# A change to a kernel

A Trainium2 kernel in raw Bass. Each change is traced through the code before it is run; then its result is given, and at the end why.

## The inputs

From the reference program:

~~~python
kernel_name = 'mk_gnn_resnorm_d1_gnn_r8_697fc6'
~~~

The reference program's inputs, by name, type and shape:

~~~text
x: float32 [6250, 256]
src: int32 [100000]
dst: int32 [100000]
L0_gnn_Wq: float32 [256, 256]
L0_gnn_bq: float32 [256]
L0_gnn_Wk: float32 [256, 256]
L0_gnn_bk: float32 [256]
L0_gnn_Wv: float32 [256, 256]
L0_gnn_bv: float32 [256]
L0_gnn_Wp: float32 [256, 256]
L0_gnn_bp: float32 [256]
L0_gnn_ln_g: float32 [256]
L0_gnn_ln_b: float32 [256]
L0_gnn_W1: float32 [1024, 256]
L0_gnn_b1: float32 [1024]
L0_gnn_W2: float32 [256, 1024]
L0_gnn_b2: float32 [256]
~~~

## The kernel

This version passes the check below. Parts that the changes do not touch are left out, as marked.

~~~python
import concourse.bass as bass
from concourse import mybir
from contextlib import ExitStack
P = 128
C, H = 256, 8
HD = C // H
HIDDEN = 4 * C
KC = C // P
FC = HIDDEN // P
ACC = C + H
TILES = 4
SLOTS = 8
HALF_TURN = SLOTS // 2
HALF = 16
WIN = 32
WINDOW_STARTS = (0, 10, 25, 41)
AHEAD = 3
# ... lines 18 to 28 left out
SB = 2 * P
# ... lines 30 to 42 left out
def configure(nodes, edges):
    global NODES, EDGES, BATCHES, PAIRS, TURNS, HALVES, EDGE_COLS, FULL_TILES, REST
# ... lines 45 to 47 left out
    HALVES = -(-edges // (P * HALF))
    BATCHES = HALVES * HALF // TILES
    PAIRS = BATCHES // 2
    TURNS = -(-(BATCHES + 3) // SLOTS)
# ... lines 52 to 56 left out
    X_TILES += [divmod(2 * p + 5, SLOTS) + (X_TILE,) for p in range(X_ODD)]
    X_TILES += [(turn, X_SLOT, X_TILE) for turn in range(TURNS) if x_turn(turn)]
    EDGE_COLS = BATCHES * TILES
# ... lines 60 to 65 left out
    SUPERBLOCKS = -(-nodes // SB)
# ... lines 67 to 91 left out
def gnn_program(nc, xT, x, x_src, w_qkvT, b_kv, wpT, b_rows, ln_gb, w1T, b1, w2T, edge_src, edge_dst, edge_dstT,
# ... lines 93 to 96 left out
    q_dram = nc.dram_tensor("q_rows", [Q_UNITS * SB, C], f32).ap()
    agg_dram = nc.dram_tensor("agg_rows", [ROWS, ACC], f32).ap()
    ctx, early = ExitStack(), ExitStack()
    with ctx:
        def sb(name, shape, dt=f32, stack=ctx):
            return stack.enter_context(nc.sbuf_tensor(name, shape, dt))
        def sem(name):
            return ctx.enter_context(nc.semaphore(name))
# ... lines 105 to 137 left out
        onehotT = sb("onehotT", [P, 4, 2 * P])
        onehot = sb("onehot", [P, 4, PAIR_TILES, WIN])
        qwin = sb("qwin", [P, 4, C])
# ... lines 141 to 175 left out
        kv = sb("kv", [P, SLOTS, TILES, 2 * C])
# ... lines 177 to 180 left out
        quad = ctx.enter_context(nc.psum_tensor("quad", [P, 4, 512], f32))
        bank4 = ctx.enter_context(nc.psum_tensor("bank4", [P, 512], f32))
        bank5 = ctx.enter_context(nc.psum_tensor("bank5", [P, 512], f32))
        bank6 = ctx.enter_context(nc.psum_tensor("bank6", [P, 512], f32))
        bank7 = ctx.enter_context(nc.psum_tensor("bank7", [P, 512], f32))
# ... lines 186 to 222 left out
        s_kv = [sem(f"kv_in{t}") for t in range(SLOTS)]
# ... lines 224 to 234 left out
        s_qe = sem("q_rows_ready")
        s_prod = sem("prod_ready")
        s_score = sem("score_ready")
        s_clip = sem("clipped_ready")
        s_exp = sem("exp_ready")
        s_ev = sem("weighted_ready")
# ... lines 241 to 267 left out
        f_ev = sem("ffn1_biased")
        f_gelu = sem("gelu_done")
        f_tail = sem("last_gelus_done")
        f_f2 = sem("ffn2_done")
        f_z = sem("z_ready")
        f_out = sem("y_out_ready")
        f_st = sem("out_stored")
        g_turn = sem("general_tiles_done")
        g_src = sem("general_sources_in")
        g_dst = sem("general_destinations_in")
        g_q = sem("general_window_q_in")
        g_kv = [sem(f"general_kv_in{i}") for i in range(HALF)]
        g_win = sem("general_window_ready")
        g_loc = sem("general_dloc_ready")
        g_oh = sem("general_onehot_ready")
        g_ohT = sem("general_onehot_transposed")
        g_ohTc = sem("general_onehotT_copied")
        g_qe = sem("general_q_rows_ready")
        g_prod = sem("general_prod_ready")
        g_score = sem("general_score_ready")
        g_clip = sem("general_clipped_ready")
        g_exp = sem("general_exp_ready")
        g_ev = sem("general_weighted_ready")
        g_acc = sem("general_tile_summed")
        g_st = sem("general_sums_stored")
        g_in = sem("general_node_rows_in")
        g_node = sem("general_node_steps")
        g_out = sem("general_out_stored")
        s_gate_pool = sem("gate_pool")
        s_gate_dve = sem("gate_dve")
        s_gate_pe = sem("gate_pe")
        s_gate_sp = sem("gate_sp")
        block = ctx.enter_context(nc.Block())
        def weight_part(t):
            return (slice(t, t + 1), slice(C, 3 * C)) if t < KC else (slice(0, KC), slice(0, C))
        early_x = [xq_sb[:], wvT[:].rearrange("p (k n) -> p k n", k=KC)]
        early_q = [q_next[:], y_out[:]]
        def x_rows(k):
            if k >= X_EARLY:
                return xg[:, k - X_EARLY]
            return hid[:, k] if k < FC else z[:, k - FC]
        def exists(n, count):
            return 0 <= n < count if isinstance(n, int) else True
        def turns(eng, body):
            for turn in range(LOOP_FROM):
                body(turn, turn // 2, turn % 2)
            if LOOPED:
                with eng.Fori(LOOP_FROM // 2, LOOP_FROM // 2 + LOOPED) as r:
                    body(2 * r, r, 0)
                    body(2 * r + 1, r, 1)
            for turn in range(LOOP_FROM + 2 * LOOPED, TURNS):
                body(turn, turn // 2, turn % 2)
        def gathered(n):
            if not isinstance(n, int) or n < SLOTS:
                return TILES
            return sum((n // 2 * PAIR_TILES + 2 * t + n % 2) * P < EDGES for t in range(TILES))
        def moments_done(turn):
            return turn + max(turn - 2, 0) if isinstance(turn, int) else 2 * turn - 2
        def pairs_needed(s):
            return min(4 * s + 3, PAIRS) if isinstance(s, int) else 4 * s + 3
        def general_tiles(eng, window_start=None, group_start=None, tile=None, window_end=None):
            with eng.Fori(0, WINDOWS) as w:
                if window_start:
                    window_start(w)
                with eng.Fori(0, HALVES) as g:
                    if group_start:
                        group_start(w * HALVES + g, g)
                    for i in range(HALF if tile else 0):
                        tile((w * HALVES + g) * HALF + i, w * HALVES + g, i)
                if window_end:
                    window_end(w)
        def general_nodes(eng, body):
            body(0)
            with eng.Fori(1, SUPERBLOCKS) as s:
                body(s)
        def on_general(eng, path):
            eng.wait_ge(s_flag, 1)
            flag = eng.value_load(general_flag[0:1, 0:1], min_val=0, max_val=1)
            with eng.If(flag > 0):
                path()
        def gather_rows(rows, index):
            return nc.gpsimd.indirect_dma_start(
                out=rows, out_offset=None, in_=kv_dram,
                in_offset=bass.IndirectOffsetOnAxis(ap=index, axis=0))
        def guard_den():
            return nc.vector.tensor_scalar(den[:], agg_in[:, :, C:ACC], 1e-30, None, ALU.max)
        def invert_den():
            return nc.vector.reciprocal(rden[:], den[:])
        def divide_sums():
            return nc.vector.tensor_tensor(wv[:].rearrange("p a (h d) -> p a h d", d=HD),
                                           agg_in[:, :, 0:C].rearrange("p a (h d) -> p a h d", d=HD),
                                           rden[:].unsqueeze(3).broadcast_to([P, 2, H, HD]), ALU.mult)
        def wv_transposes(bank=bank6):
            for a in range(2):
                for k in range(KC):
                    last = nc.tensor.transpose(bank[:, (a * KC + k) * P:(a * KC + k + 1) * P],
                                               wv[:, a, k * P:(k + 1) * P], ident[:])
            return last
        def copy_wvT(bank=bank6):
            return nc.scalar.activation(wvT[:], bank[:], ACT.Copy)
        def bias_matmul(rows, col):
            cols = slice(col, col + rows.shape[1])
            nc.tensor.matmul(rows, one_rows[:], bias_rows[:, cols], start=True, stop=False)
        def out_projection():
            bias_matmul(bank6[:], 0)
            for a in range(2):
                for k in range(KC):
                    last = nc.tensor.matmul(bank6[:, a * C:(a + 1) * C],
                                            wvT[:, (a * KC + k) * P:(a * KC + k + 1) * P],
                                            wp_sb[:, k * C:(k + 1) * C], start=False, stop=(a == 1 and k == KC - 1))
            return last
# ... lines 379 to 382 left out
        def h_transposes():
            for k in range(KC):
                for a in range(2):
                    last = nc.tensor.transpose(bank7[:, k * SB + a * P:k * SB + (a + 1) * P],
                                               hn[:, a, k * P:(k + 1) * P], ident[:])
            return last
        def scale_hT():
            for k in range(KC):
                last = nc.scalar.activation(hT[:, k], bank7[:, k * SB:(k + 1) * SB], ACT.Identity,
                                            scale=lngb_sb[:, k, 0:1], bias=lngb_sb[:, k, 1:2])
            return last
        def ffn1_pair(pair, bank=bank7):
            for j in range(2):
                f = 2 * pair + j
                for k in range(KC):
                    last = nc.tensor.matmul(bank[:, j * SB:(j + 1) * SB],
                                            w1_sb[:, k * HIDDEN + f * P:k * HIDDEN + (f + 1) * P],
                                            hT[:, k], start=(k == 0), stop=(k == KC - 1))
            return last
        def bias_pair(pair, bank=bank7):
            for j in range(2):
                f = 2 * pair + j
                last = nc.scalar.activation(hid[:, f], bank[:, j * SB:(j + 1) * SB], ACT.Identity,
                                            bias=b1_sb[:, f:f + 1])
            return last
        def gelu_hidden(fs=range(FC)):
            return nc.scalar.activation(hid[:, fs.start:fs.stop], hid[:, fs.start:fs.stop], ACT.Gelu)
        def ffn2_part(fs, bank=bank6):
            if fs[0] == 0:
                bias_matmul(bank[:], 2 * C)
            for f in fs:
                for a in range(2):
                    last = nc.tensor.matmul(bank[:, a * C:(a + 1) * C], hid[:, f, a * P:(a + 1) * P],
                                            w2_sb[:, f * C:(f + 1) * C], start=False,
                                            stop=(a == 1 and f == FC - 1))
            return last
        def output_sum(bank=bank6):
            return nc.vector.tensor_tensor(z[:], bank[:].rearrange("p (a c) -> p a c", c=C), xx[:], ALU.add)
        def moments(tiles, step):
            rows = [(i, x2[:, i] if i < 2 else z[:, i - 2]) for i in range(tiles.start, tiles.stop)]
            step(*[nc.vector.bn_stats(stats[:, i], v) for i, v in rows])
            nc.vector.sem_inc(s_gate_dve, 1)
            step(*[nc.vector.bn_aggr(mv[:, i], stats[:, i]) for i, v in rows])
        def inverse_roots(tiles, step):
            y, v, half, r, t, shift = (root[:, tiles, c:c + 1] for c in range(6))
            step(nc.vector.tensor_scalar(v, mv[:, tiles, 1:2], EPS, None, ALU.add))
            step(nc.vector.tensor_scalar(half, v, -0.5, None, ALU.mult),
                 nc.vector.tensor_scalar(t.bitcast(i32), v.bitcast(i32), 1, None, ALU.logical_shift_right))
            step(nc.vector.tensor_scalar(y.bitcast(i32), t.bitcast(i32), -1.0, ROOT_MAGIC, ALU.mult, ALU.add))
            step(nc.vector.tensor_tensor(t, y, y, ALU.mult))
            step(nc.vector.tensor_tensor(t, t, half, ALU.mult))
            step(nc.vector.scalar_tensor_tensor(y, t, 1.5, y, ALU.add, ALU.mult))
            step(nc.vector.tensor_tensor(t, y, y, ALU.mult))
            step(nc.vector.tensor_tensor(r, t, v, ALU.mult))
            step(nc.vector.tensor_scalar(t, r, 0.375, -1.25, ALU.mult, ALU.add))
            step(nc.vector.tensor_tensor(t, t, r, ALU.mult))
            step(nc.vector.scalar_tensor_tensor(y, t, 1.875, y, ALU.add, ALU.mult))
            step(nc.vector.scalar_tensor_tensor(shift, mv[:, tiles, 0:1], -1.0, y, ALU.mult, ALU.mult))
        def scale_rows(to, rows, first, tiles=range(2)):
            for a in tiles:
                last = nc.scalar.activation(to[:, a], rows[:, a], ACT.Identity, scale=root[:, first + a, 0:1],
                                            bias=root[:, first + a, 5:6])
            return last
        def norm_rows(to, rows, first):
            for a in range(2):
                last = nc.vector.tensor_scalar(to[:, a], rows[:, a], mv[:, first + a, 0:1],
                                               root[:, first + a, 0:1], ALU.subtract, ALU.mult)
            return last
        def node_rows(s, dram, rows):
            if isinstance(s, int) and s == 0:
                return dram[0:FIRST_ROWS, :], rows[0:FIRST_ROWS, 0]
            return dram[bass.ds((s - 1) * SB + FIRST_ROWS, SB), :].rearrange("(a p) n -> p a n", p=P), rows[:]
        def load_sums(s):
            stored, rows = node_rows(s, agg_dram, agg_in)
            return nc.sync.dma_start(rows, stored)
        def load_x(s, x_rows=x_in):
            stored, rows = node_rows(s, x, x_rows)
            return nc.sync.dma_start(rows, stored)
        def store_out(s):
            stored, rows = node_rows(s, out, y_out)
            return nc.sync.dma_start(stored, rows)
        F2_PARTS = ((0, 1, 2), (3, 4, 5), (6, 7))
        @block.sync
        def _(sp):
            def load_weight(t):
                ks, cols = weight_part(t)
                sp.dma_start(wqkv_in[:, ks, cols], w_qkvT.rearrange("(k p) n -> p k n", p=P)[:, ks, cols])\
# ... lines 470 to 476 left out
            def load_destination_rows(turn, t):
                cols = bass.ds(turn * (SLOTS * P) + t * (HALF_TURN * P), HALF_TURN * P)
                sp.dma_start(dst_rows[:, t], edge_dstT[:, cols]).then_inc(s_drow[t], 16)
# ... lines 480 to 513 left out
            def load_q_windows(p, slot):
# ... lines 515 to 517 left out
                for i in range(TILES):
                    sp.dma_start(qwin[WIN * i:WIN * (i + 1), slot], q_dram[bass.ds(base + WINDOW_STARTS[i], WIN), :])\
# ... lines 520 to 551 left out
            def load_weights(turn, i):
# ... lines 553 to 558 left out
                if (turn, i) in ((1, 3), (1, 5)):
                    fs = slice((i // 4) * FC // 2 * P, (i // 4 + 1) * FC // 2 * P)
# ... lines 561 to 587 left out
            def edges(turn, r, parity):
                for i in range(SLOTS):
                    n = SLOTS * turn + i
# ... lines 591 to 593 left out
                    elif i == 0 and isinstance(turn, int) and turn > 0:
# ... lines 595 to 624 left out
            last = SUPERBLOCKS - 1
            load_node_sums(last)
            for s in range(max(TURNS - 4, 0), SUPERBLOCKS - 1):
                store_nodes(s)
            for a in range(2):
                sp.wait_ge(f_out, SUPERBLOCKS + a)
                first = (last - 1) * SB + FIRST_ROWS + a * P
                sp.dma_start(out[first:first + P, :], y_out[:, a]).then_inc(f_st, 16)
            sp.wait_ge(f_st, 16 * (SUPERBLOCKS + 1))
            def general():
                sp.sem_inc(g_turn, 1)
                def window(w):
                    sp.wait_ge(g_turn, w * (HALVES * HALF) + 1)
                    sp.sem_inc(s_gate_sp, 1)
                    sp.dma_start(qwin[:, 0], q_dram[bass.ds(w * P, P), :]).then_inc(g_q, 16)
# ... lines 640 to 648 left out
                    sp.wait_ge(g_st, 16 * (w + 1))
                    sp.sem_inc(s_gate_sp, 1)
                general_tiles(sp, window_start=window, group_start=group, window_end=store)
                def nodes(s):
                    if exists(s - 1, SUPERBLOCKS):
                        sp.wait_ge(g_out, 16 * s)
                        sp.sem_inc(s_gate_sp, 1)
                    load_sums(s).then_inc(g_in, 16)
                    load_x(s).then_inc(g_in, 16)
                    sp.wait_ge(g_node, GENERAL_STEPS * (s + 1))
                    sp.sem_inc(s_gate_sp, 1)
                    store_out(s).then_inc(g_out, 16)
                general_nodes(sp, nodes)
                sp.wait_ge(g_out, 16 * SUPERBLOCKS)
            on_general(sp, general)
        @block.gpsimd
        def _(pool):
            nc.gpsimd.memset(ident[:], 0.0).then_inc(s_ident, 1)
            nc.gpsimd.memset(agg_in[:], 0.0).then_inc(s_const, 1)
            nc.gpsimd.memset(x_in[:], 0.0).then_inc(s_const, 1)
            nc.gpsimd.iota(iota_row[:], [[1, P]], base=0, channel_multiplier=0,
                           allow_small_or_imprecise_dtypes=True).then_inc(s_const, 1)
            nc.gpsimd.iota(iota_col[:], [[0, 1]], base=0, channel_multiplier=1,
                           allow_small_or_imprecise_dtypes=True).then_inc(s_const, 1)
            nc.gpsimd.memset(one_col[:], 1.0).then_inc(s_const, 1)
            nc.gpsimd.iota(node_ends[:], [[SB, CHECKED]], base=FIRST_ROWS, channel_multiplier=0,
                           allow_small_or_imprecise_dtypes=True).then_inc(s_const, 1)
            nc.gpsimd.iota(q_ends[:], [[SB, Q_CHECKED]], base=EARLY_Q * SB - STORE_ROWS, channel_multiplier=0,
                           allow_small_or_imprecise_dtypes=True).then_inc(s_const, 1)
            pool.wait_ge(s_const, 7)
            for i in range(TILES):
                if i:
                    pool.wait_ge(s_placer, i)
                nc.gpsimd.iota(place_row[WIN * i:WIN * (i + 1), :], [[0, 1]], base=WINDOW_STARTS[i],
                               channel_multiplier=1, allow_small_or_imprecise_dtypes=True).then_inc(s_placer, 1)
            nc.gpsimd.memset(one_rows[:].bitcast(f32), 1.0).then_inc(s_const, 1)
            pool.wait_ge(s_ident, 1)
            pool.wait_ge(s_placer, TILES)
            nc.gpsimd.affine_select(out=ident[:], in_=ident[:], compare_op=ALU.not_equal, fill=1.0,
                                    base=0, pattern=[[-1, P]], channel_multiplier=1).then_inc(s_const, 1)
            pool.wait_ge(s_xsrc, 16)
            for k in range(len(X_TILES)):
                pool.wait_ge(s_mm, min(4 + 14 * k // 9, KV_HALVES))
                nc.gpsimd.indirect_dma_start(
                    out=x_rows(k), out_offset=None, in_=x,
                    in_offset=bass.IndirectOffsetOnAxis(ap=x_src_sb[:, k:k + 1], axis=0))\
                    .then_inc(s_xe if k < X_EARLY else s_xg, 16)
            pool.wait_ge(s_chk, 8)
            pool.wait_ge(s_lo, 16)
            for t in range(min(ST_SLOTS, UNITS)):
                pool.wait_ge(s_kvst[t], 16 * (-(-(UNITS - t) // ST_SLOTS)))
            def behind_vector_step(m, t):
                if t == 0 and exists(m - 2, BATCHES):
                    pool.wait_ge(s_ev, m - 1)
                elif t == 0:
                    pool.wait_ge(s_prod, m + 1)
                elif t == 1:
                    pool.wait_ge(s_score, m + 1)
                elif t == 2:
                    pool.wait_ge(s_clip, m + 1)
                else:
                    pool.wait_ge(s_prod, m + 2)
                pool.sem_inc(s_gate_pool, 1)
            def edges(turn, r, parity):
                for i in range(SLOTS):
                    n = SLOTS * turn + i
                    buffer = 2 * parity + i // 4
                    if not exists(n, BATCHES):
                        continue
                    if i % 4 == 0:
                        pool.wait_ge(s_src[buffer], 16 * (r + 1))
                    for t in range(gathered(n) - len(x_tiles(turn, i))):
                        col = (i % 4) * TILES + t
                        if exists(n - AHEAD, BATCHES):
                            behind_vector_step(n - AHEAD, t)
                        gather_rows(kv[:, i, t, :], src_sb[:, buffer, col:col + 1]).then_inc(s_kv[i], 16)
            turns(pool, edges)
            def general():
                def group(n, g):
                    pool.wait_ge(g_src, 16 * (n + 1))
                def tile(m, n, i):
                    pool.wait_ge(g_turn, m + 1)
                    pool.sem_inc(s_gate_pool, 1)
                    gather_rows(kv[:, 0, 0, :], src_sb[:, 0, i:i + 1]).then_inc(g_kv[i], 16)
                general_tiles(pool, group_start=group, tile=tile)
            on_general(pool, general)
        @block.tensor
        def _(pe):
            def split_matmul(rows, terms):
                passes = [(l[i], r[j]) for i, j in ((0, 0), (0, 1), (1, 0)) for l, r in terms]
                for n, (lhsT, rhs) in enumerate(passes):
                    last = nc.tensor.matmul(rows, lhsT, rhs, start=(n == 0), stop=(n == len(passes) - 1))
                return last
            def first_rows(rows):
                x_hi, x_lo = ([xT_parts[:, 0, part, k, 0:P] for k in range(KC)] for part in range(2))
                w_hi, w_lo = ([wkv_sb[:, part, k] for k in range(KC)] for part in range(2))
                pe.wait_ge(s_xhi, 1)
                for k in range(KC):
                    pe.wait_ge(s_whi, k + 1)
                    nc.tensor.matmul(rows, x_hi[k], w_hi[k], start=(k == 0), stop=False)
                for k in range(KC):
                    pe.wait_ge(s_wlo, k + 1)
                    nc.tensor.matmul(rows, x_hi[k], w_lo[k], start=False, stop=False)
                pe.wait_ge(s_xlo, 1)
                for k in range(KC):
                    last = nc.tensor.matmul(rows, x_lo[k], w_hi[k], start=False, stop=(k == KC - 1))
                return last
            for u in range(UNITS):
                if u:
                    pe.wait_ge(s_xlo, u + 1)
                for a in range(kv_halves(u)):
                    n = 2 * u + a
                    if n >= 4:
                        pe.wait_ge(s_kvb, n - 3)
                    if n == 0:
                        first_rows(quad[:, 0, :]).then_inc(s_mm, 1)
                        continue
                    split_matmul(quad[:, n % 4, :], [(
                        [xT_parts[:, u % 2, part, k, a * P:(a + 1) * P] for part in range(2)],
                        [wkv_sb[:, part, k] for part in range(2)],
                    ) for k in range(KC)]).then_inc(s_mm, 1)
            def early_units():
                pe.wait_ge(s_w[KC], 16)
                pe.wait_ge(s_bias, 2)
                pe.wait_ge(s_lo, 16)
                pe.wait_ge(s_xq, EARLY_Q)
                for e in range(EARLY_Q):
                    n = KV_HALVES + e
                    pe.wait_ge(s_kvb, n - 3)
                    for a in range(2):
                        rows = quad[:, n % 4, a * C:(a + 1) * C]
                        bias_matmul(rows, 6 * C)
                        for k in range(KC):
                            last = nc.tensor.matmul(rows, early_x[e][:, k, a * P:(a + 1) * P], wqkv_in[:, k, 0:C],
                                                    start=False, stop=(k == KC - 1))
                    last.then_inc(s_qm, 1)
            def merge(p, slot):
                pe.wait_ge(s_stc, p + 1)
                pe.wait_ge(s_csel, p + 1)
                nc.tensor.matmul(bank4[:, 0:ACC], place[:, slot % 2], staged[:, slot % 2], start=True, stop=True)\
                    .then_inc(s_mrg, 1)
            def q_rows(n, slot, p, uses):
                pe.wait_ge(s_qwin[slot // 2], 64 * uses)
                pe.wait_ge(s_ohT, p + 1)
                if exists(n - 1, BATCHES):
                    pe.wait_ge(s_prod, n)
                cols = slice(slot % 2 * P, (slot % 2 + 1) * P)
                for i in range(TILES):
                    rows = slice(WIN * i, WIN * (i + 1))
                    last = nc.tensor.matmul(quad[:, i, 0:C], onehotT[rows, slot // 2, cols], qwin[rows, slot // 2],
                                            start=True, stop=True)
                last.then_inc(s_qe, 1)
            def sums(n, slot, p):
                pe.wait_ge(s_ev, n + 1)
                if slot % 2 == 0 and exists(p - 1, PAIRS):
                    pe.wait_ge(s_accc, p)
                for i in range(TILES):
                    last = nc.tensor.matmul(bank4[WIN * i:WIN * (i + 1), 0:ACC],
                                            onehot[:, slot // 2, TILES * (slot % 2) + i, :], ev[:, slot % 4, i],
                                            start=(slot % 2 == 0 and (i > 0 or not exists(p - 1, PAIRS))),
                                            stop=(slot % 2 == 1), skip_group_check=(i == 0))
                last.then_inc(s_part, 1)
            def project_q(turn):
                pe.wait_ge(f_xq, 16 * (turn + 1))
                if exists(turn - 3, SUPERBLOCKS):
                    pe.wait_ge(f_z, turn - 2)
                for a in range(2):
                    bias_matmul(bank6[:, a * C:(a + 1) * C], 6 * C)
                    for k in range(KC):
                        last = nc.tensor.matmul(bank6[:, a * C:(a + 1) * C], xq_sb[:, k, a * P:(a + 1) * P],
                                                wqkv_in[:, k, 0:C], start=False, stop=(k == KC - 1))
                last.then_inc(f_qm, 1)
            def transpose_x(k, rows, bank=bank7, col=0):
                for j in range(KC):
                    last = nc.tensor.transpose(bank[:, col + j * P:col + (j + 1) * P], rows[:, j * P:(j + 1) * P], ident[:])
                last.then_inc(s_xgT, 1)
            def project_x(k, columns, bank=bank7):
                pe.wait_ge(s_xgTc, k + 1)
                bias_matmul(bank[:], 4 * C)
                for j in range(KC):
                    last = nc.tensor.matmul(bank[:], columns[:, j], wqkv_in[:, j, C:3 * C], start=False,
                                            stop=(j == KC - 1))
                last.then_inc(s_xkvm, 1)
            def first_x_tiles():
                pe.wait_ge(s_xe, 16 * X_EARLY)
                transpose_x(0, x_rows(0), bank7, 0)
                transpose_x(1, x_rows(1), bank7, SB)
                transpose_x(2, x_rows(2), bank4, 0)
                project_x(0, hT[:, :, 0:P])
                pe.wait_ge(s_xgTc, X_FIRST)
                project_x(1, hT[:, :, P:SB], bank4)
                pe.wait_ge(s_qb, EARLY_Q)
                q_rows(0, 0, 0, 1)
                pe.wait_ge(s_xkv, 1)
                project_x(2, xgT)
            def transpose_wv(s):
                pe.wait_ge(f_wv, s + 1)
                if exists(s + 1, Q_UNITS - EARLY_Q):
                    pe.wait_ge(f_qb, s + 2)
                if exists(s - 2, SUPERBLOCKS):
                    pe.wait_ge(f_z, s - 1)
                wv_transposes().then_inc(f_wvT, 1)
            def project_out(s):
                pe.wait_ge(f_wvTc, s + 1)
                if isinstance(s, int) and s == 0:
                    pe.wait_ge(s_wp, 16)
                out_projection().then_inc(f_y, 1)
            def transpose_h(s):
                pe.wait_ge(f_hn, s + 1)
                if exists(s - 1, SUPERBLOCKS):
                    pe.wait_ge(f_ev, 4 * s)
                h_transposes().then_inc(f_hTp, 1)
            def ffn1(s, pair):
                pe.wait_ge(f_hT, s + 1)
                if pair == 0 and isinstance(s, int) and s == 0:
                    pe.wait_ge(s_w1, 32)
                if pair > 0:
                    pe.wait_ge(f_ev, 4 * s + pair)
                ffn1_pair(pair).then_inc(f_f1, 1)
            def ffn2(s, part):
                if part == 0 and isinstance(s, int) and s == 0:
                    pe.wait_ge(s_w2, 32)
                if part == 0:
                    pe.wait_ge(f_gelu, s + 1)
                    if exists(s + 1, SUPERBLOCKS):
                        pe.wait_ge(f_x2, s + 2)
                    else:
                        pe.wait_ge(f_z, s)
                last = ffn2_part(F2_PARTS[part])
                if part == 2:
                    last.then_inc(f_f2, 1)
            def edges(turn, r, parity):
                for i in range(SLOTS):
                    n = SLOTS * turn + i
                    if exists(n + 1, BATCHES):
                        q_rows(n + 1, (i + 1) % SLOTS, 4 * turn + (i + 1) // 2, turn + (i + 1) // SLOTS + 1)
                    if i % 2 == 0 and exists(4 * turn + i // 2 - 2, PAIRS):
                        merge(4 * turn + i // 2 - 2, (i // 2 + 2) % 4)
                    if i != 5:
                        node_steps(turn, i)
                    if exists(n - 2, BATCHES):
                        sums(n - 2, (i - 2) % SLOTS, 4 * turn + (i - 2) // 2)
                    if i == 5:
                        node_steps(turn, i)
            def last_ffn1(s, pair, bank):
                pe.wait_ge(f_hT, s + 1)
                ffn1_pair(pair, quad[:, bank]).then_inc(f_f1, 1)
            def node_steps(turn, i):
                ends = isinstance(turn, int) and turn == TURNS - 1
                if i <= 3 and exists(turn - 2, SUPERBLOCKS):
                    ffn1(turn - 2, i)
                early_x = x_early(turn, i)
                if early_x and i % 2 == 0:
                    pe.wait_ge(s_xkv, early_x)
                    transpose_x(early_x, x_rows(early_x))
                if early_x and i % 2 == 1:
                    project_x(early_x, xgT)
                if i + 3 == X_SLOT and x_turn(turn):
                    if exists(turn - 2, SUPERBLOCKS):
                        pe.wait_ge(f_ev, 4 * (turn - 1))
                    k = x_index(turn, X_SLOT)
                    pe.wait_ge(s_xrow, k - X_EARLY + 1)
                    transpose_x(k, distance)
                if i + 2 == X_SLOT and x_turn(turn):
                    project_x(x_index(turn, X_SLOT), xgT)
                if i == 1 and exists(turn, Q_UNITS - EARLY_Q):
                    project_q(turn)
                if i == 3 and exists(turn - 1, SUPERBLOCKS):
                    transpose_wv(turn - 1)
                if i == 4 and exists(turn - 1, SUPERBLOCKS):
                    project_out(turn - 1)
                if i == 7 and not ends and exists(turn - 1, SUPERBLOCKS):
                    transpose_h(turn - 1)
                if i >= 5 and not ends and exists(turn - 2, SUPERBLOCKS):
                    ffn2(turn - 2, i - 5)
            pe.wait_ge(s_const, 9)
            early_units()
            pe.wait_ge(s_place, 2)
            pe.wait_ge(s_kvb, KV_HALVES)
            pe.wait_ge(s_chk, 8)
            nc.tensor.transpose(bank6[0:1, 0:P], margins[:, 4:5], ident[:]).then_inc(s_chkT, 1)
            pe.wait_ge(s_iota, 1)
            first_x_tiles()
            pe.wait_ge(s_chk, 11)
            turns(pe, edges)
            s = SUPERBLOCKS - 1
            pe.wait_ge(f_gelu, s - 1)
            pe.wait_ge(s_prod, BATCHES)
            ffn2_part(range(FC), quad[:, 1]).then_inc(f_f2, 1)
# ... lines 938 to 956 left out
            pe.wait_ge(s_ev, BATCHES)
            pe.wait_ge(f_x2, s + 1)
            for a, bank in enumerate((bank5, bank6)):
                rows = bank[:, 0:C]
                bias_matmul(rows, 2 * C)
                for f in range(FC):
                    if a == 0:
                        pe.wait_ge(f_tail, FC + f + 1)
                    done = nc.tensor.matmul(rows, hid[:, f, a * P:(a + 1) * P], w2_sb[:, f * C:(f + 1) * C],
                                            start=False, stop=(f == FC - 1))
                done.then_inc(f_f2, 1)
            def general():
                def tile(m, n, i):
# ... lines 970 to 972 left out
                    nc.tensor.matmul(quad[:, 0, 0:C], onehotT[:, 0, 0:P], qwin[:, 0], start=True, stop=True)\
# ... lines 974 to 998 left out
        def _(act):
# ... lines 1000 to 1019 left out
            def transposed_onehots(p, slot, uses):
# ... lines 1021 to 1028 left out
                nc.scalar.activation(onehotT[:, slot], distance[:], ACT.Relu, scale=-1.0, bias=one_col[:])                    .then_inc(s_ohT, 1)
            def exponent(n, slot):
                act.wait_ge(s_clip, n + 1)
                if exists(n - 1, BATCHES):
                    act.wait_ge(s_ev, n)
                if exists(n - 4, BATCHES):
# ... lines 1035 to 1069 left out
            def copy_x_kv(k, batch, tile, bank=bank7):
                turn, i = batch
                act.wait_ge(s_xkvm, k + 1)
                if exists(turn - 1, TURNS):
                    act.wait_ge(s_ev, SLOTS * (turn - 1) + i + 1)
# ... lines 1075 to 1088 left out
            def row_moments(rows, first, steps):
                tiles = slice(first, first + 2)
                for a in range(2):
                    done = nc.scalar.activation(hn[:, a], rows[:, a], ACT.Copy,
# ... lines 1093 to 1099 left out
                for a in range(2):
                    done = nc.scalar.activation(hn[:, a], rows[:, a], ACT.Square, scale=ROOT_SHARE,
# ... lines 1102 to 1140 left out
            def last_gelus(s):
                act.wait_ge(f_f2, s)
                for f in range(FC):
                    act.wait_ge(f_f1, 4 * s + f // 2 + 1)
                    nc.scalar.activation(hid[:, f], quad[:, (2, 3, 0, 1)[f // 2], f % 2 * SB:(f % 2 + 1) * SB],
# ... lines 1146 to 1175 left out
            def edges(turn, r, parity):
                for i in range(SLOTS):
                    n = SLOTS * turn + i
                    if exists(n - 1, BATCHES):
                        exponent(n - 1, (i - 1) % SLOTS)
# ... lines 1181 to 1185 left out
                    if isinstance(turn, int) and n == BATCHES:
# ... lines 1187 to 1190 left out
                    if isinstance(turn, int) and n == BATCHES + 1:
# ... lines 1192 to 1197 left out
            for e in range(EARLY_Q):
                act.wait_ge(s_qm, e + 1)
                nc.scalar.activation(early_q[e].rearrange("p a c -> p (a c)"), quad[:, (KV_HALVES + e) % 4], ACT.Copy)\
# ... lines 1201 to 1225 left out
            def general():
                def tile(m, n, i):
                    act.wait_ge(g_ohT, m + 1)
                    nc.scalar.activation(onehotT[:, 0, 0:P], bank4[:, 0:P], ACT.Copy).then_inc(g_ohTc, 1)
# ... lines 1230 to 1248 left out
        def _(dve):
# ... lines 1250 to 1253 left out
            def add_biases(u):
                for a in range(kv_halves(u)):
# ... lines 1256 to 1259 left out
                    nc.vector.tensor_tensor(kv_out[:, u % ST_SLOTS, a], quad[:, n % 4, :], bkv_sb[:], ALU.add)\
# ... lines 1261 to 1273 left out
            def copy_last_pair(kind, values):
                for odd in range(2):
                    full = (LAST_TILES + 1 - odd) // 2
                    cols = slice(TILES * odd, TILES * odd + full)
                    if full:
                        done = nc.vector.tensor_copy(parts[:, kind, cols],
                                                     values[:, last_pair + cols.start:last_pair + cols.stop])
# ... lines 1281 to 1285 left out
            def check_step(k):
# ... lines 1287 to 1300 left out
                if k == 2:
                    nc.vector.tensor_scalar(minus_start[:], bases_sb[:, 0:PAIRS], place_row[:], -1.0,
                                            ALU.add, ALU.mult).then_inc(s_start, 1)
# ... lines 1304 to 1332 left out
                if k == 12:
                    dve.wait_ge(s_chk, 5)
                    nc.vector.tensor_scalar(margins[:, 3:4], margins[:, 1:2], -1.0, float(WIN - 1), ALU.mult, ALU.add)\
# ... lines 1336 to 1341 left out
            def set_flag():
                dve.wait_ge(s_chkT, 1)
                dve.wait_ge(s_rise, 1)
                nc.vector.tensor_scalar(slack[:, 0:PAIRS], base_rise[0:1], -1.0, float(STORE_ROWS - 1), ALU.mult, ALU.add)
                nc.vector.tensor_tensor(slack[:, PAIRS:PAIRS + CHECKED],
                                        bases_sb[0:1, 0:4 * CHECKED].rearrange("p (s f) -> p s f", f=4)[:, :, 3],
                                        node_ends[:], ALU.subtract)
                nc.vector.tensor_tensor(slack[:, PAIRS + CHECKED:PAIRS + CHECKED + Q_CHECKED], q_ends[:],
                                        bases_sb[0:1, 5:PAIRS:4], ALU.subtract).then_inc(s_chk, 1)
                nc.vector.tensor_reduce(least[:, 0:1], bank6[0:1, 0:P], AX.X, ALU.min).then_inc(s_chk, 1)
                dve.wait_ge(s_chk, 10)
                nc.vector.tensor_reduce(least[:, 1:2], slack[:], AX.X, ALU.min).then_inc(s_chk, 1)
                dve.wait_ge(s_chk, 11)
                nc.vector.tensor_tensor(least[:, 2:3], least[:, 0:1], least[:, 1:2], ALU.min).then_inc(s_chk, 1)
                dve.wait_ge(s_chk, 12)
                nc.vector.tensor_scalar(general_flag[:], least[:, 2:3], 0.0, None, ALU.is_lt).then_inc(s_flag, 1)
            def weight_low(t):
                dve.wait_ge(s_whi, t + 1)
                nc.vector.tensor_tensor(wkv_sb[:, 1, t], wqkv_in[:, t, C:3 * C],
                                        wkv_sb[:, 0, t].bitcast(f32), ALU.subtract).then_inc(s_wlo, 1)
            weight_low(0)
            x_low(0)
            for t in range(1, KC):
                weight_low(t)
            x_low(1)
            dve.wait_ge(s_bq, 16)
            for u in range(UNITS):
                add_biases(u)
                if u + 2 < UNITS:
                    x_low(u + 2)
                if u == min(BIAS_SPLIT[1], UNITS - 1):
                    dve.wait_ge(s_bias, 1)
                    nc.vector.tensor_tensor(bias_lo[:], bias_in[:], bias_rows[0:1].bitcast(f32), ALU.subtract)\
                        .then_inc(s_bias, 1)
                for k in range(CHECK_STEPS):
                    if u == min(CHECK_FROM + k, UNITS - 1):
                        check_step(k)
            def onehots(p, slot):
                if exists(p - 1, PAIRS):
                    dve.wait_ge(s_exp, 2 * p - 1)
                if exists(p - 4, PAIRS):
                    dve.wait_ge(s_part, 2 * p - 6)
                nc.vector.tensor_tensor(onehot[:, slot],
                                        dloc[:, bass.ds(p * PAIR_TILES, PAIR_TILES)].unsqueeze(2)
                                        .broadcast_to([P, PAIR_TILES, WIN]),
                                        bank5[:, IOTA_COL:IOTA_COL + WIN].unsqueeze(1)
                                        .broadcast_to([P, PAIR_TILES, WIN]),
                                        ALU.is_equal).then_inc(s_oh, 1)
            def products(n, slot, turn):
                dve.wait_ge(s_kv[slot], kv_done(turn, slot) - 16 * (TILES - gathered(n)))
                if x_tiles(turn, slot):
                    dve.wait_ge(s_xkv, x_index(turn, slot) + 1)
                dve.wait_ge(s_qe, n + 1)
                if exists(n - 2, BATCHES):
                    dve.wait_ge(s_score, n - 1)
                nc.vector.tensor_tensor(prod[:, slot % 2].rearrange("p (i c) -> p i c", c=C), kv[:, slot, :, 0:C],
                                        quad[:, :, 0:C], ALU.mult).then_inc(s_prod, 1)
            def scores(n, slot):
                dve.wait_ge(s_prod, n + 1)
                if exists(n - 2, BATCHES):
                    dve.wait_ge(s_clip, n - 1)
                nc.vector.tensor_reduce(score[:, slot % 2], prod[:, slot % 2].rearrange("p (h d) -> p h d", d=HD),
                                        AX.X, ALU.add).then_inc(s_score, 1)
            def clip(n, slot):
                dve.wait_ge(s_score, n + 1)
                if exists(n - 2, BATCHES):
                    dve.wait_ge(s_exp, n - 1)
                nc.vector.tensor_scalar(clipped[:, slot % 2], score[:, slot % 2], CLIP / SCALE, -CLIP / SCALE,
                                        ALU.min, ALU.max).then_inc(s_clip, 1)
            def weight(n, slot):
                dve.wait_ge(s_exp, n + 1)
                first = EX_COL + slot % 2 * TILES * H
                nc.vector.tensor_tensor(ev[:, slot % 4, :, 0:C].rearrange("p i (h d) -> p i h d", d=HD),
                                        kv[:, slot, :, C:2 * C].rearrange("p i (h d) -> p i h d", d=HD),
                                        bank5[:, first:first + TILES * H].rearrange("p (i h) -> p i h", h=H)
                                        .unsqueeze(3).broadcast_to([P, TILES, H, HD]),
                                        ALU.mult).then_inc(s_ev, 1)
            def normalise(s):
                dve.wait_ge(f_agg, 16 * (s + 1))
                if exists(s - 1, SUPERBLOCKS):
                    dve.wait_ge(f_rden, s)
                guard_den().then_inc(f_den, 1)
                dve.wait_ge(f_den, s + 1)
                if exists(s - 1, SUPERBLOCKS):
                    dve.wait_ge(f_wv, s)
                invert_den().then_inc(f_rden, 1)
                dve.wait_ge(f_rden, s + 1)
                if exists(s - 1, SUPERBLOCKS):
                    dve.wait_ge(f_wvT, s)
                divide_sums().then_inc(f_wv, 1)
            def residual(s, x_rows=x_in):
                dve.wait_ge(f_y, s + 1)
                dve.wait_ge(f_x, 16 * (s + 1))
                if exists(s - 1, SUPERBLOCKS):
                    dve.wait_ge(f_xx, s)
                    dve.wait_ge(f_hn, s)
                first_residual(x_rows).then_inc(f_x2, 1)
            def residual_twice(s, x_rows=x_in):
                dve.wait_ge(f_x2, s + 1)
                if exists(s - 1, SUPERBLOCKS):
                    dve.wait_ge(f_z, s)
                second_residual(x_rows).then_inc(f_xx, 1)
            def output(s, bank=bank6):
                dve.wait_ge(f_f2, s + 1)
                dve.wait_ge(f_xx, s + 1)
                if exists(s - 1, SUPERBLOCKS):
                    dve.wait_ge(f_out, s)
                output_sum(bank).then_inc(f_z, 1)
            def norm_tiles(c):
                return slice(0 if exists(c, SUPERBLOCKS) else 2, 4 if exists(c - 2, SUPERBLOCKS) else 2)
# ... lines 1452 to 1488 left out
            def edges(turn, r, parity):
                for i in range(SLOTS):
                    n = SLOTS * turn + i
                    if exists(n - 1, BATCHES):
                        clip(n - 1, (i - 1) % SLOTS)
                    if exists(n, BATCHES):
# ... lines 1495 to 1497 left out
                    if exists(n - 2, BATCHES):
                        weight(n - 2, (i - 2) % SLOTS)
                    node_steps(turn, i)
                    if exists(n, BATCHES):
# ... lines 1502 to 1509 left out
            output(s - 2, quad[:, 1])
# ... lines 1511 to 1520 left out
            for a, bank in enumerate((bank5, bank6)):
                tiles = slice(2 + a, 3 + a)
# ... lines 1523 to 1527 left out
            def general():
# ... lines 1529 to 1545 left out
                def tile(m, n, i):
# ... lines 1547 to 1550 left out
                    nc.vector.tensor_tensor(prod[:, 0, 0:C], kv[:, 0, 0, 0:C], quad[:, 0, 0:C], ALU.mult)\
# ... lines 1552 to 1559 left out
                    nc.vector.tensor_tensor(ev[:, 0, 0, 0:C].rearrange("p (h d) -> p h d", d=HD),
                                            kv[:, 0, 0, C:2 * C].rearrange("p (h d) -> p h d", d=HD),
                                            ev[:, 0, 0, C:ACC].unsqueeze(2).broadcast_to([P, H, HD]),
                                            ALU.mult).then_inc(g_ev, 1)
# ... lines 1564 to 1572 left out
                def nodes(s):
# ... lines 1574 to 1586 left out
                    moments(slice(0, 2), step)
                    inverse_roots(slice(0, 2), step)
# ... lines 1589 to 1592 left out
                    moments(slice(2, 4), step)
                    inverse_roots(slice(2, 4), step)
# ... lines 1595 to 1598 left out
def kernel(**inputs):
# ... lines 1600 to 1610 left out
    rows_dst = np.full((TURNS * SLOTS, TILES, P), NO_NODE, dst.dtype)
    rows_dst[:BATCHES] = tiles_dst.reshape(BATCHES, TILES, P)
    firsts = np.minimum(np.arange(PAIRS) * PAIR_TILES * P, EDGES - 1)
    bases = np.concatenate([np.zeros(1, dst.dtype), dst[firsts[1:]], np.full(1, NODES - 1, dst.dtype)])
    arrays = {
        "xT": np.concatenate([x.T, np.zeros((C, (Q_UNITS + 1) * SB - NODES), x.dtype)], axis=1),
        "x": x,
        "x_src": src.reshape(EDGE_COLS, P)[order][[(SLOTS * turn + i) * TILES + t for turn, i, t in X_TILES]].T,
# ... lines 1619 to 1640 left out
~~~

## The check

Each version is built for the chip and then run in the instruction-level simulator with its race detector on. The run must end, and the outputs must be finite and agree with the reference within bounds. A version can fail by a data race, a semaphore race, a deadlock, NaN or inf, wrong values, a read of memory that it has not written, or a refusal by the build. The simulator fills memory that was never written with NaN and refuses most reads of bytes that still belong to an earlier tile.

## Change 1, to the kernel above

~~~diff
--- before.py
+++ after.py
@@ -317,6 +317,8 @@
                     body(2 * r + 1, r, 1)
             for turn in range(LOOP_FROM + 2 * LOOPED, TURNS):
                 body(turn, turn // 2, turn % 2)
+        def q_half(slot):
+            return slice(slot % 2 * C, (slot % 2 + 1) * C)
         def gathered(n):
             if not isinstance(n, int) or n < SLOTS:
                 return TILES
@@ -790,13 +792,13 @@
             def q_rows(n, slot, p, uses):
                 pe.wait_ge(s_qwin[slot // 2], 64 * uses)
                 pe.wait_ge(s_ohT, p + 1)
-                if exists(n - 1, BATCHES):
-                    pe.wait_ge(s_prod, n)
+                if exists(n - 2, BATCHES):
+                    pe.wait_ge(s_prod, n - 1)
                 cols = slice(slot % 2 * P, (slot % 2 + 1) * P)
                 for i in range(TILES):
                     rows = slice(WIN * i, WIN * (i + 1))
-                    last = nc.tensor.matmul(quad[:, i, 0:C], onehotT[rows, slot // 2, cols], qwin[rows, slot // 2],
-                                            start=True, stop=True)
+                    last = nc.tensor.matmul(quad[:, i, q_half(slot)], onehotT[rows, slot // 2, cols],
+                                            qwin[rows, slot // 2], start=True, stop=True)
                 last.then_inc(s_qe, 1)
             def sums(n, slot, p):
                 pe.wait_ge(s_ev, n + 1)
@@ -839,6 +841,7 @@
                 project_x(1, hT[:, :, P:SB], bank4)
                 pe.wait_ge(s_qb, EARLY_Q)
                 q_rows(0, 0, 0, 1)
+                q_rows(1, 1, 0, 1)
                 pe.wait_ge(s_xkv, 1)
                 project_x(2, xgT)
             def transpose_wv(s):
@@ -880,8 +883,8 @@
             def edges(turn, r, parity):
                 for i in range(SLOTS):
                     n = SLOTS * turn + i
-                    if exists(n + 1, BATCHES):
-                        q_rows(n + 1, (i + 1) % SLOTS, 4 * turn + (i + 1) // 2, turn + (i + 1) // SLOTS + 1)
+                    if exists(n + 2, BATCHES):
+                        q_rows(n + 2, (i + 2) % SLOTS, 4 * turn + (i + 2) // 2, turn + (i + 2) // SLOTS + 1)
                     if i % 2 == 0 and exists(4 * turn + i // 2 - 2, PAIRS):
                         merge(4 * turn + i // 2 - 2, (i // 2 + 2) % 4)
                     if i != 5:
@@ -1395,7 +1398,7 @@
                 if exists(n - 2, BATCHES):
                     dve.wait_ge(s_score, n - 1)
                 nc.vector.tensor_tensor(prod[:, slot % 2].rearrange("p (i c) -> p i c", c=C), kv[:, slot, :, 0:C],
-                                        quad[:, :, 0:C], ALU.mult).then_inc(s_prod, 1)
+                                        quad[:, :, q_half(slot)], ALU.mult).then_inc(s_prod, 1)
             def scores(n, slot):
                 dve.wait_ge(s_prod, n + 1)
                 if exists(n - 2, BATCHES):
~~~

### Trace

1. The diff, hunk by hunk.
 - New helper `q_half(slot)`: columns 0:256 for an even slot, 256:512 for an odd one, with C=256.
 - `q_rows`: the wait moves from `s_prod >= n` to `s_prod >= n - 1`, and the output moves from `quad[:, i, 0:C]` to `quad[:, i, q_half(slot)]`. It touches the four PSUM banks of `quad`.
 - `first_x_tiles`: adds `q_rows(1, 1, 0, 1)`.
 - Tensor `edges`: `q_rows(n + 2, (i + 2) % SLOTS, ...)` replaces `n + 1`.
 - `products`: reads `quad[:, :, q_half(slot)]`.

2. Shapes and banks of the new operands. `quad` is `[P, 4, 512]` f32, so one index of the middle dim is 2048 bytes, exactly one bank. An even slot uses bytes 0 to 1023 of each of the four banks, an odd slot bytes 1024 to 2047. The matmul output is 256 columns, inside one bank. The read in `products` is `[P, 4, 256]`, the same shape as `prod` viewed with c=C and as `kv[:, slot, :, 0:C]`. It has one PSUM input and one SBUF input, which is legal for VectorE.

3. Index check of `q_rows`. The prologue issues n=0 and n=1. Turn 0, i=0 issues n=2, slot 2, p=1, uses=1. At i=5 it issues n=7, slot 7, p=3, uses=1. At i=6 it issues n=8, slot 0, p=4, uses=2, and at i=7 n=9, slot 1, p=4, uses=2. Turn 1, i=0 issues n=10, slot 2, p=5, uses=2. No batch is skipped or repeated, and `exists(n + 2, BATCHES)` ends the list at BATCHES-1. In the looped turns `exists` is true for a register value, as before. Slot parity equals batch parity because SLOTS is 8, so `products(n, slot)` reads the half that `q_rows(n)` wrote. The values would be right on that account.

4. Does `start=True` on one half hurt the other half? The Trainium skill's PSUM page says that `first_mm` clears the written bits over the whole bank on the quadrants written, but not the data. Each matmul in `q_rows` is a complete group with `start=True, stop=True`, and VectorE reads data only. No partial sum is open in the other half, so this loses nothing.

5. Is the same half overwritten too soon? `q_rows(n)` overwrites what `products(n-2)` read. `products(n-2)` raises `s_prod` to n-1, and the new wait is `pe.wait_ge(s_prod, n - 1)`. For n=2 the wait is 1, met by `products(0)`. The bytes themselves are protected.

6. Is the other half of the same bank being read meanwhile? Take n=2. PE may issue `q_rows(2)` once `s_prod >= 1`. `products(1)` on VectorE needs `s_qe >= 2`, which `q_rows(1)` already gave in the prologue, plus its gathers and `s_score` conditions. `products(1)` therefore may run at once after `products(0)` and its neighbours. `q_rows(2)` writes banks 0 to 3, columns 0:256, and `products(1)` reads banks 0 to 3, columns 256:512. The matmuls span all four quadrants on contraction and write all 128 output partitions (the `cols` slice is 128 wide), so every quadrant is shared.

7. What could order the two accesses of step 6? PE's waits in `q_rows(2)` are `s_qwin[1]`, `s_ohT >= 2` and `s_prod >= 1`; none comes from `products(1)`. VectorE's waits in `products(1)` are `s_kv[1]`, possibly `s_xkv`, and `s_qe >= 2`; none needs `q_rows(2)`, whose increment makes 3. The old line `pe.wait_ge(s_prod, n)` was exactly this edge, and it is gone. The waits of the transposed one-hots behind `s_ohT` are in omitted lines, but the one-hots are per pair. An odd n shares its pair with n-1, so for it `s_ohT` and `s_qwin` add no new edge at all.

8. The odd case is the clean one. At n=3, PE at i=1 waits `s_prod >= 2`, while `products(2)` waits `s_qe >= 3`, given by `q_rows(2)`. Between `q_rows(2)` and `q_rows(3)` PE issues `merge` if it exists (for turn 0, i=0 pair -2 does not), the node steps, and no `sums` (batch -2 does not exist). Nothing there waits for `products(2)`. For a middle trip, turn 2, i=1, n=17: `q_rows(19)` waits `s_prod >= 18`, and `products(18)` is free from `s_qe >= 19`. `sums(14)` of i=0 lies before it on the PE queue and waits `s_ev >= 15` and `s_accc >= 7`. Both are older than `products(18)`.

9. The very first trip: `q_rows(0, 0, 0, 1)` then `q_rows(1, 1, 0, 1)`. The second has no `s_prod` wait since `exists(-1, ...)` is false, and its `s_qwin[0]` and `s_ohT` values are already met. `products(0)` needs `s_qe >= 1` and its rows, and has no wait on `s_qe >= 2`. So the matmuls of batch 1 and the VectorE read of batch 0 are unordered in banks 0 to 3.

10. Is a shared bank with disjoint columns a fault? The Trainium skill's PSUM page states that a TensorE write and a VectorE read in the same bank and 32-partition quadrant collide, whether the bytes are the same or disjoint columns, and that the hardware raises an error rather than stalling. The kernel elsewhere respects this. The exponents alternate by `EX_COL + slot % 2 * TILES * H` in `bank5`, yet `exponent` still waits `s_ev >= n`, so ScalarE does not write while `weight` reads; `onehots`, which reads `bank5` too, waits `s_exp >= 2 * p - 1`. The halves of `quad` have no such guard now.

11. Could a deadlock come before it? PE now asks for pair p's `s_ohT` one batch earlier, ahead of `sums(n - 2)`. The ScalarE lines that place `transposed_onehots`, and the sync lines that place `load_q_windows`, are left out, so a cycle through `s_part` cannot be settled. At the prologue, pair 0 serves both calls, so the unordered accesses of step 9 arise before any such cycle could bite.

12. The tail: `ffn2_part(range(FC), quad[:, 1])` waits `s_prod >= BATCHES`, which covers both halves. The prologue's `q_rows(1)` follows `s_qb >= EARLY_Q` and `s_kvb >= KV_HALVES`, so early readers of `quad` are finished. The general path uses columns 0:C with its own waits, untouched.

13. Weighing: indices, shapes and byte reuse hold. The PSUM bank rule does not: `q_rows(n)` and `products(n-1)` are unordered on all four banks, from batch 1 onward and on every batch after. A hidden-line deadlock is a lesser possibility. The forecast is a PSUM bank conflict reported by the race detector.

Verdict before the run: it fails with a data race (chance of passing: 5 in 100).

### Result

The version failed with a data race.

~~~text
PsumBankConflict: PSUM bank conflict (core 0): DVE READ(quad) and the earlier PE WRITE(quad) both use PSUM bank 0, partitions 0-31, and nothing orders them: the earlier instruction is PE instruction #324 and engine DVE is only synchronized with PE instructions through #323.
Prior Instruction I-4928 :  PE Matmult wait:S[transposed_onehots_ready]>=1 out=[dt.float32@quad_set+256:[[2048, 128], [1, 256]]] in=[dt.float32@qwin_set:[[1024, 32], [1, 256]], dt.float32@onehotT_set+128:[[1024, 32], [1, 128]]] start_tensor_calc=True stop_tensor_calc=True tile_size=(32, 128) tile_position=(0, 0) 
Current Instruction I-9152 : DVE TensorTensor wait:S[q_rows_ready]>=1 out=[dt.float32@prod_set:[[2048, 128], [1, 1024]]] in=[dt.float32@kv_set:[[16384, 128], [512, 4], [1, 256]], dt.float32@quad_set:[[2048, 128], [512, 4], [1, 256]]] op=AluOpType.mult  update:S[prod_ready]++1
~~~

## Trying a fix

Steps 6, 7 and 9 found it. The message's PE Matmult, I-4928, writes quad_set+256 in `q_rows(1, 1, 0, 1)`; I-9152 is `products(0)`, waiting for S[q_rows_ready]>=1, which synchronises DVE only through PE #323, not #324. Each parity needs banks of its own.

~~~diff
--- before.py
+++ after.py
@@ -319,5 +319,5 @@
                 body(turn, turn // 2, turn % 2)
         def q_half(slot):
-            return slice(slot % 2 * C, (slot % 2 + 1) * C)
+            return slice(slot % 2 * 2, slot % 2 * 2 + 2)
         def gathered(n):
             if not isinstance(n, int) or n < SLOTS:
@@ -796,8 +796,13 @@
                     pe.wait_ge(s_prod, n - 1)
                 cols = slice(slot % 2 * P, (slot % 2 + 1) * P)
-                for i in range(TILES):
+                for i in (0, 2, 1, 3):
+                    if i == 1:
+                        pe.wait_ge(s_qm, n + EARLY_Q + 1)
                     rows = slice(WIN * i, WIN * (i + 1))
-                    last = nc.tensor.matmul(quad[:, i, q_half(slot)], onehotT[rows, slot // 2, cols],
-                                            qwin[rows, slot // 2], start=True, stop=True)
+                    last = nc.tensor.matmul(quad[:, q_half(slot).start + i // 2, i % 2 * C:(i % 2 + 1) * C],
+                                            onehotT[rows, slot // 2, cols], qwin[rows, slot // 2],
+                                            start=True, stop=True)
+                    if i == 2:
+                        last.then_inc(s_qm, 1)
                 last.then_inc(s_qe, 1)
             def sums(n, slot, p):
@@ -1399,5 +1404,6 @@
                     dve.wait_ge(s_score, n - 1)
                 nc.vector.tensor_tensor(prod[:, slot % 2].rearrange("p (i c) -> p i c", c=C), kv[:, slot, :, 0:C],
-                                        quad[:, :, q_half(slot)], ALU.mult).then_inc(s_prod, 1)
+                                        quad[:, q_half(slot)].rearrange("p b c -> p (b c)")
+                                        .rearrange("p (i c) -> p i c", c=C), ALU.mult).then_inc(s_prod, 1)
             def scores(n, slot):
                 dve.wait_ge(s_prod, n + 1)
~~~

Even batches use banks 0 and 1, odd ones 2 and 3, so `q_rows(n)` shares no bank with `products(n - 1)`, and `s_prod >= n - 1` guards reuse. Two row tiles now write each bank; the wait on `s_qm` keeps them apart. That semaphore stands at EARLY_Q before `q_rows(0)`, and its earlier waits are over by `s_qb >= EARLY_Q`. The main risk is a hidden deadlock: one-hots and windows are wanted one batch earlier, and their producers are left out. Chance of passing: 62 in 100.

The patched version passed the check.

The pass confirms that separate bank pairs remove the conflict while `n + 2` and `s_prod >= n - 1` stay. The patch cures the fault, though it was not run on a chip. It gives up the overlap of tiles 0 and 2 with tiles 1 and 3; no run tested that `s_qm` wait alone. That the earlier `s_qm` waits are over by `s_qb >= EARLY_Q` was a guess at the left-out increment. The patch does not rest on it: the new increments come after the early units' increments in PE's order, so they are ordered after the ones that those waits count. Neither the change nor the patch touches the general path, and its PE waits before the `quad` matmul are left out.

## Why change 1 failed

The rule: two engines may not use one PSUM bank and 32-partition quadrant unordered, even on disjoint columns. The race detector enforces it and the PSUM page of the Trainium skill states it.

Before the change, `pe.wait_ge(s_prod, n)` held batch n until `products(n-1)` had read.

A chip would be exposed too: that page says the collision raises an error and colliding reads mostly return wrong data. Whether the two overlap in time there was not run.

The trace in hindsight. The forecast was right. Step 9 named the reported pair, and step 10 supplied the deciding rule.

Step 6 is false in a detail: "plus its gathers and `s_score` conditions". For `products(1)`, `exists(n - 2, BATCHES)` is exists(-1), false, so there is no `s_score` wait; this leaves the finding intact.

Step 13's "on every batch after" was not shown: step 7 left the even n open, because the waits of `transposed_onehots`, which raises `s_ohT`, are in left-out ScalarE lines. Step 8's "Nothing there waits" also leans on left-out `x_early` values.

The failing run settles the prologue pair only. The deadlock doubt of step 11 did not come true in the check: the patched version still issues `n + 2`, with the same earlier demand for `s_ohT`, and its run ended.

To carry over. When a PSUM buffer is double-buffered by column halves and a cross-engine wait is relaxed, check whether both halves lie in one 2 KiB bank and quadrant, and trace the first added prologue call, whose guard may be skipped.
